# A change to a kernel

A Trainium2 kernel in Tile for eight cores. Each change is traced through the code before it is run; then its result is given, and at the end why.

## The inputs

From the reference program:

~~~python
kernel_name = 'mk_decoder_preln_d1_seqx_r4_562931'
~~~

The reference program's inputs, by name, type and shape, before any split over the cores:

~~~text
x: bfloat16 [16, 256, 256]
ctx_512: bfloat16 [16, 256, 128]
L0_attn_Wq: bfloat16 [256, 256]
L0_attn_Wk: bfloat16 [256, 256]
L0_attn_Wv: bfloat16 [256, 256]
L0_attn_lambda_params: bfloat16 [4]
L0_attn_g1: bfloat16 [256]
L0_attn_g2: bfloat16 [16]
L0_attn_g3: bfloat16 [256]
L0_attn_W1: bfloat16 [256, 256]
L0_attn_W2: bfloat16 [256, 256]
L0_xattn_Wq: bfloat16 [256, 256]
L0_xattn_bq: bfloat16 [256]
L0_xattn_Wk: bfloat16 [128, 256]
L0_xattn_bk: bfloat16 [256]
L0_xattn_Wv: bfloat16 [128, 256]
L0_xattn_bv: bfloat16 [256]
L0_ffn_wi: bfloat16 [1024, 256]
L0_ffn_bi: bfloat16 [1024]
L0_ffn_wo: bfloat16 [256, 1024]
L0_ffn_bo: bfloat16 [256]
L0_ffn_lora_A: bfloat16 [8, 16, 256]
L0_ffn_lora_B: bfloat16 [8, 1024, 16]
L0_ffn_gate_w: bfloat16 [8, 256]
L0_ffn_gate_b: bfloat16 [8]
~~~

## The kernel

This version passes the check below.

~~~python
import numpy as np
import ml_dtypes
from concourse import mybir
import concourse.bass as bass
from concourse.libnrt import PhysicalAddress, get_dma_mask_from_physical, logical_to_physical_core_id
BF = mybir.dt.bfloat16
F32 = mybir.dt.float32
ALU = mybir.AluOpType
ACTF = mybir.ActivationFunctionType
AX = mybir.AxisListType
EPS = float(np.finfo(np.float32).eps)
SCALE = 1.0 / float(np.sqrt(128.0))
def input_shard_spec():
    c = ("core_a", "core_b", "hbm")
    return {"x": (c, None, None), "ctx_512": (c, None, None)}
NENG = 8
ORDER = """
M0 UN3 UN2 SQ3 UN0 SS3 SQ2 UN1 SS2 SQ0 BP SS0 SQ1 SS1 V0 RL RE BE Y1 Y3 SP1 C0 Y0 VE0 Y2 PS M1 S23
S22 V1 TL1 S21 TE1 S20 UA2 UA3 TL0 AT3 PSE TE0 VE1 UA1 UA0 CH AT1 AT0 AT2 ME0 XA0 SP8 TT0 TT1 GP XA1
TD1 TD0 XA3 SP3 W11 ME1 W10 XA2 CL GE1 GE0 SP1 W22 W23 X12 LP W20 BB11 BN2 BB13 X13 BB00 BN3 XL2 W21
X10 XN2 XL3 BN0 X11 SP4 XT2 XL0 BN1 XY2 XN0 XN3 SP3 SC2 XL1 XT3 XN1 XT0 MX2 XY3 XY0 P2 SP2 SC3 RC2
PT2 XT1 MX3 SC0 PE2 XY1 P3 AV2 MX0 X22 PT3 SC1 PE3 RC3 ZB2 P0 AV3 MX1 PT0 RC0 P1 PE0 X23 ZL2 SP2 AV0
ZB3 PT1 BB12 ZN2 BB10 PE1 ZL3 X20 AV1 ZB0 ZT2 ZN3 ZE2 RC1 X21 ZL0 SP2 PU2 ZB1 ZT3 ZN0 ZE3 ZL1 SP2
PU3 WI16 ZN1 ZT0 WI12 RA1 ZE0 WI11 ZT1 WI13 ZE1 WI17 RB1 PU0 MK10 PU1 MK11 WI14 RA0 WI10 UP10 UP11
WI01 UE10 WI00 RB0 WI15 U017 U016 MK00 U014 U012 H013 U013 MK01 U011 U015 U010 UP00 H012 UP01 UE00
H010 UE01 SP1 U000 UE11 U001 BB02 H011 WI05 LD0 U005 UD14 UD10 UD12 UD17 UD15 UD16 UD13 H112 UD11
BB01 H113 WI03 U003 H000 WI02 HS13 U002 WI04 LD1 HS11 H001 U004 UD01 UD00 BB03 H002 HS10 WI06 U006
GT0 WI07 U007 UD03 HS00 UD02 UD05 UD04 WO10 H102 GT1 WO11 H003 HS12 WO12 WO13 HS01 WO14 WO15 HS02
WO16 WO17 UD07 UD06 MN2 WO00 H103 MN3 WO01 WO02 HS03 WO03 WO04 WO05 WO06 WO07 MN0 MN1
"""
PLACE = {}
for _e, _n in {
    'A': 'ZE0 ZE1 XY2 PE2 ZE2 XY3 PE3 ZE3 ME0 VE0 UE10 VE1 CH BE',
    'B': 'HS2 HS3',
    'D': 'XY0 PE0 XY1 PE1 ZN1 XN3 TD0 UE00 UE01 TD1 UE11 ME1 HS0 HS1',
    'G': 'XN0 ZN0 XN1 XN2 ZN2 ZN3',
}.items():
    PLACE.update((n, _e) for n in _n.split())
def _mask(src, dst):
    m = get_dma_mask_from_physical(src, dst)
    bits = [i for i in range(16) if m >> i & 1]
    assert len(bits) >= NENG, bits
    return sum(1 << i for i in bits[:NENG])
def _consts():
    p = np.arange(128)
    bf = np.zeros((128, 128 + 128 + 128 + 8), np.float32)
    bf[:, 0:128] = np.eye(128)
    for q in range(4):
        for d in range(16):
            for k in range(2):
                bf[32 * q + 16 + d, 128 + 32 * q + 16 * k + d] = 1.0
    bf[:, 256:384] = 1.0
    bf[:, 384:392] = np.arange(8)[None, :]
    f = np.zeros((128, 6), np.float32)
    for t in range(4):
        f[:, t] = ((p % 64) // 16) == t
    e = p % 16
    f[:, 4] = SCALE * (e < 8)
    f[:, 5] = -SCALE * (e >= 8)
    return bf.astype(ml_dtypes.bfloat16), f
def kernel(tc, ins, outs):
    nc = tc.nc
    PE, V, A, G, SP = nc.tensor, nc.vector, nc.scalar, nc.gpsimd, nc.sync
    cb_np, cf_np = _consts()
    cb_d = nc.inline_tensor(cb_np, name="cb_tab")
    cf_d = nc.inline_tensor(cf_np, name="cf_tab")
    with tc.sbuf_pool(name="w", bufs=1) as w, tc.sbuf_pool(name="s", bufs=2) as sp, tc.psum_pool(name="ps", bufs=7) as pp:
        def bank(dt=F32):
            return pp.tile([128, 512 if dt == F32 else 1024], dt, name="bk", tag="bk")
        spin_w = w.tile([128, 512], BF, name="spin_w")
        V.memset(spin_w[:], 0.0)
        spin_o = pp.tile([128, 512], F32, name="spin_o", bufs=1)
        def spin(n, cols=512):
            rhs = spin_w[:, 0:cols]
            for _ in range(n):
                PE.matmul(spin_o[:, 0 : rhs.shape[-1]], lhsT=spin_w[:, 0:128], rhs=rhs, start=True, stop=True)
        eps = w.tile([128, 4], F32, name="eps")
        for i, v in enumerate((1e-5 * EPS / (1.0 + EPS), 1e-5, 16 * EPS, 256 * EPS)):
            V.memset(eps[:, i : i + 1], v)
        LNEXP = "natural_log_exp_and_others"
        A.preload_act_table_set(LNEXP)
        x_t = w.tile([128, 4, 256], BF, name="x_t")
        xin = ins["x"][:, :, :].rearrange("b (h t) f -> t (b h) f", t=128)
        for b in range(2):
            SP.dma_start(out=x_t[:, 2 * b : 2 * b + 2, :], in_=xin[:, 2 * b : 2 * b + 2, :])
        cf = w.tile([128, 6], F32, name="cf")
        cb = w.tile([128, 392], BF, name="cb")
        SP.dma_start(out=cb[:], in_=cb_d[:, :])
        ident = cb[:, 0:128]
        sel = cb[:, 128:256]
        ones = cb[:, 256:384]
        iota8 = cb[:, 384:392]
        T = w.tile([128, 4, 32, 32], BF, name="T")
        G.memset(T[:, :, 16:32, 16:32], 0.0)
        def tload(name, rows, cols, key, src=None):
            t = w.tile([128, cols // 128, rows], BF, name=name)
            SP.dma_start_transpose(out=t[:], in_=src if src is not None else ins[key][:, :])
            return t
        def colload(name, key, n):
            t = w.tile([128, n], BF, name=name)
            SP.dma_start(out=t[:], in_=ins[key][:].rearrange("(c p) -> p c", p=128))
            return t
        def rowload(name, key, n):
            t = w.tile([1, n], BF, name=name)
            SP.dma_start(out=t[:], in_=ins[key][:].unsqueeze(0))
            return t
        def bload(name, key, n):
            t = w.tile([128, n], BF, name=name)
            SP.dma_start(out=t[:], in_=ins[key][:].unsqueeze(0).to_broadcast([128, n]))
            return t
        def load(name, key, shape):
            t = w.tile(shape, BF, name=name)
            SP.dma_start(out=t[:], in_=ins[key][:, :])
            return t
        g1c = colload("g1c", "L0_attn_g1", 2)
        Wn = []
        for nm in ("Wq", "Wk", "Wv"):
            t = w.tile([128, 2, 256], BF, name=nm + "n")
            SP.dma_start(out=t[:], in_=ins["L0_attn_" + nm][:, :].rearrange("(c p) f -> p c f", p=128))
            Wn.append(t)
        SP.dma_start(out=cf[:], in_=cf_d[:, :])
        lam = bload("lam", "L0_attn_lambda_params", 4)
        ctxT = tload("ctxT", 512, 128, None, ins["ctx_512"][:, :, :].rearrange("b k c -> (b k) c"))
        xWk = load("xWk", "L0_xattn_Wk", [128, 256])
        bkc = colload("bkc", "L0_xattn_bk", 2)
        xWqT = tload("xWqT", 256, 256, "L0_xattn_Wq")
        xWv = load("xWv", "L0_xattn_Wv", [128, 256])
        bqc = colload("bqc", "L0_xattn_bq", 2)
        bvr = rowload("bvr", "L0_xattn_bv", 256)
        g2b = bload("g2b", "L0_attn_g2", 16)
        g3b = bload("g3b", "L0_attn_g3", 256)
        W1T = tload("W1T", 256, 256, "L0_attn_W1")
        W2T = tload("W2T", 256, 256, "L0_attn_W2")
        AT = tload("AT", 128, 256, None, ins["L0_ffn_lora_A"][:, :, :].rearrange("e r d -> (e r) d"))
        gw = load("gw", "L0_ffn_gate_w", [8, 256])
        gbr = rowload("gbr", "L0_ffn_gate_b", 8)
        bir = w.tile([8, 128], BF, name="bir")
        SP.dma_start(out=bir[:], in_=ins["L0_ffn_bi"][:].rearrange("(f p) -> f p", p=128))
        bor = rowload("bor", "L0_ffn_bo", 256)
        indb = w.tile([8, 8, 256], BF, name="indb")
        G.tensor_copy(indb[:], ident[0:8, 0:8].unsqueeze(2).to_broadcast([8, 8, 256]))
        wiT = w.tile([128, 2, 1024], BF, name="wiT")
        for i in range(4):
            SP.dma_start_transpose(out=wiT[:, :, i * 256 : i * 256 + 256], in_=ins["L0_ffn_wi"][i * 256 : i * 256 + 256, :])
        Bn = w.tile([128, 8, 8, 16], BF, name="Bn")
        for i in range(4):
            SP.dma_start(out=Bn[:, 2 * i : 2 * i + 2].rearrange("p e j r -> p e (j r)"), in_=ins["L0_ffn_lora_B"][2 * i : 2 * i + 2, :, :].rearrange("e (p j) r -> p e (j r)", j=8))
        woT = w.tile([128, 8, 256], BF, name="woT")
        for i in range(4):
            SP.dma_start_transpose(out=woT[:, 2 * i : 2 * i + 2, :], in_=ins["L0_ffn_wo"][:, i * 256 : i * 256 + 256])
        g1f = w.tile([128, 2], F32, name="g1f")
        V.tensor_copy(g1f[:], g1c[:])
        lp = w.tile([128, 2], F32, name="lp")
        lam2 = lam[:].rearrange("p (a b) -> p a b", b=2)
        V.tensor_tensor(lp[:], lam2[:, :, 0], lam2[:, :, 1], ALU.mult)
        le = w.tile([128, 2], F32, name="le")
        A.activation(le[:], lp[:], ACTF.Exp)
        lmb = w.tile([128, 1], F32, name="lmb")
        V.scalar_tensor_tensor(lmb[:], le[:, 0:1], 0.2, le[:, 1:2], ALU.add, ALU.subtract)
        kvec = w.tile([128, 1], F32, name="kvec")
        V.scalar_tensor_tensor(kvec[:], cf[:, 5:6], lmb[:, 0:1], cf[:, 4:5], ALU.mult, ALU.add)
        def rsqrt(dst, src, eps_col, scale=1.0):
            A.activation(dst, src, ACTF.Ln, bias=eps[:, eps_col : eps_col + 1], scale=scale)
            A.activation(dst, dst, ACTF.Exp, scale=-0.5)
        def stats(src, eps):
            mv = w.tile([128, 2, 2], F32, name="mv", tag="mv", bufs=4)
            for q in range(2):
                st = w.tile([128, 6], F32, name="st", tag="st", bufs=4)
                V.bn_stats(st[:], src[:, q, :])
                V.bn_aggr(mv[:, q, :], st[:])
            rs = w.tile([128, 2], F32, name="rs", tag="rs", bufs=4)
            rsqrt(rs[:], mv[:, :, 1], eps)
            return mv, rs
        def norm_a(src, mv, rs):
            xn = w.tile([128, 2, 256], BF, name="xn", tag="xn", bufs=3)
            ps = bank(BF)
            pv = ps[:].rearrange("p (c t) -> p c t", c=2)
            nb = w.tile([128, 1], F32, name="nb", tag="nb", bufs=4)
            V.scalar_tensor_tensor(nb[:], mv[:, 1, 0:1], -1.0, rs[:, 1:2], ALU.mult, ALU.mult)
            V.tensor_scalar(xn[:, 0, :], src[:, 0, :], mv[:, 0, 0:1], rs[:, 0:1], ALU.subtract, ALU.mult)
            A.activation(xn[:, 1, :], src[:, 1, :], ACTF.Identity, bias=nb[:], scale=rs[:, 1:2])
            for q in range(2):
                for c in range(2):
                    PE.transpose(pv[:, c, q * 128 : q * 128 + 128], xn[:, q, c * 128 : c * 128 + 128], ident)
            return pv, xn
        def norm_b(pv, name):
            xT = w.tile([128, 2, 256], BF, name=name, tag="xT", bufs=4)
            for c in range(2):
                V.tensor_scalar(xT[:, c, :], pv[:, c, 0:256], g1f[:, c : c + 1], None, ALU.mult)
            return xT
        st1 = [stats(x_t[:, 2 * b : 2 * b + 2, :], 0) for b in range(2)]
        def attn_w(i):
            t = w.tile([128, 2, 256], BF, name="WT%d" % i)
            ps = bank(BF)
            for c in range(2):
                for e in range(2):
                    PE.transpose(ps[:, c * 256 + e * 128 : c * 256 + e * 128 + 128], Wn[i][:, e, c * 128 : c * 128 + 128], ident)
            if i == 1:
                V.tensor_copy(t[:].rearrange("p c e -> p (c e)"), ps[:, 0:512])
            else:
                A.activation(t[:].rearrange("p c e -> p (c e)"), ps[:, 0:512], ACTF.Copy)
            return t
        spin(70, 16)
        spin(4)
        WqT = attn_w(0)
        WkT = attn_w(1)
        xTs, pn = [], []
        with tc.high_priority():
            pn.append(norm_a(x_t[:, 0:2, :], *st1[0])[0])
            xTs.append(norm_b(pn[0], "xT"))
        WvT = attn_w(2)
        pn.append(norm_a(x_t[:, 2:4, :], *st1[1])[0])
        xTs.append(norm_b(pn[1], "xT"))
        ET = mybir.EngineType
        pqk, pvs, mns, exs = {}, {}, {}, {}
        def qkv(q):
            ps = pqk[q] = bank()
            pv_ = pvs[q] = bank()
            lt = [xTs[q // 2][:, c, (q % 2) * 128 : (q % 2) * 128 + 128] for c in range(2)]
            for i, wt in enumerate((WqT, WkT)):
                for c in range(2):
                    PE.matmul(ps[:, i * 256 : i * 256 + 256], lhsT=lt[c], rhs=wt[:, c, :], start=(c == 0), stop=(c == 1))
            for c in range(2):
                PE.matmul(pv_[:, 0:256], lhsT=lt[c], rhs=WvT[:, c, :], start=(c == 0), stop=(c == 1))
        def elu_min(q, eng):
            mns[q] = sp.tile([128, 512], F32, name="mn", bufs=3), eng
            if eng is V:
                V.tensor_scalar(mns[q][0][:], pqk[q][:], 0.0, None, ALU.min)
            else:
                A.activation(mns[q][0][:], pqk[q][:], ACTF.Relu, scale=-1.0)
        def elu_exp(q):
            mn, eng = mns[q]
            exs[q] = sp.tile([128, 512], F32, name="ex", bufs=3)
            A.activation(exs[q][:], mn[:], ACTF.Exp, scale=1.0 if eng is V else -1.0)
        def elu_out(q):
            V.scalar_tensor_tensor(
                T[:, q, :, 0:16],
                exs[q][:].rearrange("p (h e) -> p h e", e=16),
                -1.0,
                pqk[q][:].rearrange("p (h e) -> p h e", e=16),
                ALU.add,
                ALU.max,
            )
        def v_out(q):
            A.activation(T[:, q, 0:16, 16:32], pvs[q][:, 0:256].rearrange("p (h e) -> p h e", e=16), ACTF.Copy)
        bkf = w.tile([128, 2], F32, name="bkf")
        kT = w.tile([128, 2, 512], BF, name="kT")
        def ctx_k(c):
            ps = bank()
            PE.matmul(ps[:], lhsT=xWk[:, c * 128 : c * 128 + 128], rhs=ctxT[:, 0, :], start=True, stop=True)
            A.activation(kT[:, c, :], ps[:], ACTF.Identity, bias=bkf[:, c : c + 1])
        with tc.manual_schedule(engines={ET.Activation, ET.PE, ET.DVE}):
            qkv(0)
            elu_min(0, V)
            v_out(0)
            qkv(1)
            elu_min(1, V)
            elu_exp(0)
            v_out(1)
            qkv(2)
            elu_min(2, V)
            elu_exp(1)
            v_out(2)
            elu_out(0)
            elu_exp(2)
            qkv(3)
            elu_min(3, A)
            elu_out(1)
            elu_exp(3)
            elu_out(2)
            v_out(3)
            elu_out(3)
            V.tensor_copy(bkf[:], bkc[:])
            spin(60, 16)
            for c in range(2):
                ctx_k(c)
        QV = w.tile([128, 128, 16], BF, name="QV")
        KZ = w.tile([128, 128, 16], BF, name="KZ")
        for half in range(2):
            pL = [bank(BF) for k in range(2)]
            for k in range(2):
                for hh in range(8):
                    for q in range(4):
                        PE.transpose(pL[k][32 * q : 32 * q + 32, hh * 128 : hh * 128 + 128], T[:, q, 16 * k + half * 8 + hh, :], ident, tile_position=(0, 32 * q))
            for dst, src, sc in ((QV, pL[0], None), (KZ, pL[1], kvec)):
                for th, eng in ((0, A), (1, V)):
                    o = dst[:, 64 * th : 64 * th + 64, half * 8 : half * 8 + 8]
                    i_ = src[:].rearrange("p (h t) -> p t h", t=128)[:, 64 * th : 64 * th + 64, :]
                    if eng is A:
                        A.activation(o, i_, ACTF.Copy, scale=1.0 if sc is None else sc[:, 0:1])
                    elif sc is None:
                        V.tensor_copy(o, i_)
                    else:
                        V.tensor_scalar(o, i_, sc[:, 0:1], None, ALU.mult)
        QVf = QV[:].rearrange("p t h -> p (t h)")
        KZf = KZ[:].rearrange("p t h -> p (t h)")
        VT = w.tile([128, 16, 128], BF, name="VT")
        for hf in range(2):
            pvt = bank(BF)
            for i in range(8):
                tb = hf * 8 + i
                PE.transpose(pvt[:, i * 128 : i * 128 + 128], QVf[:, tb * 128 : tb * 128 + 128], ident)
            A.activation(VT[:, hf * 8 : hf * 8 + 8, :].rearrange("p a b -> p (a b)"), pvt[:], ACTF.Copy)
        AL = w.tile([128, 128, 16], BF, name="AL")
        ALv = AL[:].rearrange("p (tb j t) h -> p tb j (t h)", j=2, t=4)
        mask = cf[:, 0:4].unsqueeze(1).unsqueeze(3).to_broadcast([128, 8, 4, 16])
        Sm = {}
        def score_block(hf, q):
            ps = bank()
            for i in range(8):
                for j in range(2):
                    g = (hf * 8 + i) * 2 + j
                    PE.matmul(
                        ps[64 * j : 64 * j + 64, i * 64 : i * 64 + 64],
                        lhsT=KZf[32 * q : 32 * q + 32, g * 64 : g * 64 + 64],
                        rhs=QVf[32 * q : 32 * q + 32, g * 64 : g * 64 + 64],
                        start=True, stop=True, tile_position=(32 * q, 64 * j),
                    )
            sm = sp.tile([128, 512], BF, name="sm", tag="sm", bufs=8)
            smv = sm[:].rearrange("p (g t h) -> p g t h", t=4, h=16)
            psv = ps[:].rearrange("p (g t h) -> p g t h", t=4, h=16)
            if q == 2:
                for t in range(4):
                    A.activation(smv[:, :, t, :], psv[:, :, t, :], ACTF.Copy, scale=cf[:, t : t + 1])
            else:
                V.tensor_tensor(smv, psv, mask, ALU.mult)
            Sm[hf, q] = sm
        def av_block(hf):
            pj = [bank(), bank()]
            for q in range(4):
                for i in range(8):
                    for j in range(2):
                        PE.matmul(
                            pj[j][32 * q : 32 * q + 32, i * 64 : i * 64 + 64],
                            lhsT=VT[64 * j : 64 * j + 64, hf * 8 + i, 32 * q : 32 * q + 32],
                            rhs=Sm[hf, q][64 * j : 64 * j + 64, i * 64 : i * 64 + 64],
                            start=True, stop=True, tile_position=(64 * j, 32 * q),
                        )
            A.activation(ALv[:, hf * 8 : hf * 8 + 8, 0, :], pj[0][:].rearrange("p (g c) -> p g c", c=64), ACTF.Copy)
            V.tensor_copy(ALv[:, hf * 8 : hf * 8 + 8, 1, :], pj[1][:].rearrange("p (g c) -> p g c", c=64))
        M = w.tile([128, 2, 512], BF, name="M")
        chi = w.tile([1, 512], BF, name="chi")
        clo = w.tile([1, 512], BF, name="clo")
        vv = w.tile([128, 4, 256], BF, name="vv")
        psM, psV = {}, {}
        def ctx_M(c):
            ps = bank()
            psM[c] = ps
            for e in range(2):
                PE.matmul(ps[:], lhsT=xWqT[:, e, c * 128 : c * 128 + 128], rhs=kT[:, e, :], start=(e == 0), stop=(e == 1))
        def ctx_v(k2):
            ps = bank()
            psV[k2] = ps
            for kk in range(2):
                kc = k2 * 2 + kk
                o = ps[:, kk * 256 : kk * 256 + 256]
                PE.matmul(o, lhsT=ctxT[:, 0, kc * 128 : kc * 128 + 128], rhs=xWv[:], start=True, stop=False)
                PE.matmul(o, lhsT=ones[0:1, :], rhs=bvr[:], start=False, stop=True)
        AG = w.tile([128, 2, 136], BF, name="AG")
        BT = w.tile([128, 1024], BF, name="BT")
        Bj = w.tile([128, 8, 128], BF, name="Bj")
        bo2 = w.tile([1, 2, 256], BF, name="bo2")
        G.tensor_scalar(bo2[:], bor[:].unsqueeze(1).to_broadcast([1, 2, 256]), 2.0, None, ALU.mult)
        G.tensor_copy(AG[:, :, 0:128], AT[:])
        G.tensor_copy(Bj[:].rearrange("p j (e r) -> p e j r", r=16), Bn[:])
        at = w.tile([128, 4, 256], BF, name="at")
        xa = w.tile([128, 4, 256], F32, name="xa")
        atT = w.tile([128, 2, 512], BF, name="atT")
        x1 = w.tile([128, 4, 256], F32, name="x1")
        x2 = w.tile([128, 4, 256], F32, name="x2")
        g316 = w.tile([128, 256], BF, name="g316")
        V.tensor_scalar(g316[:], g3b[:], 16.0, None, ALU.mult)
        gx = w.tile([128, 32], F32, name="gx")
        V.memset(gx[:, 0:16], 1.0)
        V.tensor_scalar(gx[:, 16:32], g2b[:], 0.8 * 4.0, None, ALU.mult)
        sel4 = w.tile([128, 128], BF, name="sel4")
        V.tensor_tensor(sel4[:].rearrange("p (q c) -> p q c", c=32), sel.rearrange("p (q c) -> p q c", c=32), gx[:].unsqueeze(1).to_broadcast([128, 4, 32]), ALU.mult)
        R = {}
        def tl(name, shape, dt=F32, tag=None, bufs=4):
            t = sp.tile(shape, dt, name=tag or name, tag=tag or name, bufs=bufs)
            R[name] = t
            return t
        def evac(n, o, i_):
            if PLACE[n] == "A":
                A.activation(o, i_, ACTF.Copy)
            else:
                V.tensor_copy(o, i_)
        def col(name, q, shape=None):
            key = "%s%d" % (name, q // 2)
            if key not in R:
                tl(key, shape, F32, name, 2)
            return R[key]
        def heads(i):
            return R["py%d" % i][:].rearrange("p (h q k d) -> p h q k d", h=4, q=4, k=2)
        def o_UN(i):
            R["py%d" % i] = bank()
            for hh in range(4):
                PE.matmul(R["py%d" % i][:, hh * 128 : hh * 128 + 128], lhsT=AL[:, :, 4 * i + hh], rhs=sel4[:], start=True, stop=True)
        def o_SQ(i):
            A.activation(tl("sq%d" % i, [128, 4, 4, 16], F32, "sq")[:], heads(i)[:, :, :, 0, :], ACTF.Square)
        ss = w.tile([128, 16, 4], F32, name="ss")
        rr = w.tile([128, 16, 4], F32, name="rr")
        y2 = w.tile([128, 4, 256], BF, name="y2")
        y2v = y2[:].rearrange("p q (h d) -> p h q d", d=16)
        def o_SS(i):
            V.tensor_reduce(ss[:, 4 * i : 4 * i + 4, :], R["sq%d" % i][:], AX.X, ALU.add)
        def o_RL():
            A.activation(rr[:], ss[:], ACTF.Ln, bias=eps[:, 2:3])
        def o_RE():
            A.activation(rr[:], rr[:], ACTF.Exp, scale=-0.5)
        def o_Y(i):
            hs = slice(4 * i, 4 * i + 4)
            V.tensor_tensor(y2v[:, hs], heads(i)[:, :, :, 1, :], rr[:, hs, :].unsqueeze(3).to_broadcast([128, 4, 4, 16]), ALU.mult)
        def o_S2(q):
            A.activation(tl("s2j%d" % q, [128, 256], F32, "s2j", 2)[:], y2[:, q, :], ACTF.Square, accum_out=col("s2", q, [128, 2])[:, q % 2 : q % 2 + 1])
        def o_TL(b):
            A.activation(col("r2", 2 * b, [128, 2])[:], R["s2%d" % b][:], ACTF.Ln, bias=eps[:, 3:4])
        def o_TE(b):
            A.activation(R["r2%d" % b][:], R["r2%d" % b][:], ACTF.Exp, scale=-0.5)
        def o_UA(q):
            V.tensor_scalar(tl("u%d" % q, [128, 256], BF, "u1")[:], g316[:], R["r2%d" % (q // 2)][:, q % 2 : q % 2 + 1], 1.0, ALU.mult, ALU.add)
        def o_AT(q):
            V.tensor_tensor(at[:, q, :], y2[:, q, :], R["u%d" % q][:], ALU.mult)
        def o_XA(q):
            G.tensor_tensor(xa[:, q, :], x_t[:, q, :], at[:, q, :], ALU.add)
        def o_TT(b):
            pv = R["tt%d" % b] = bank(BF)[:, 0:512].rearrange("p (c t) -> p c t", c=2)
            for qq in range(2):
                for c in range(2):
                    PE.transpose(pv[:, c, qq * 128 : qq * 128 + 128], at[:, 2 * b + qq, c * 128 : c * 128 + 128], ident)
        def o_TD(b):
            evac("TD%d" % b, atT[:, :, b * 256 : b * 256 + 256], R["tt%d" % b])
        def o_W1(b):
            ps = R["w1%d" % b] = bank()
            for c in range(2):
                for e in range(2):
                    PE.matmul(ps[:, c * 256 : c * 256 + 256], lhsT=W1T[:, e, c * 128 : c * 128 + 128], rhs=atT[:, e, b * 256 : b * 256 + 256], start=(e == 0), stop=(e == 1))
        def o_GE(b):
            A.activation(tl("hT%d" % b, [128, 2, 256], BF, "hT", 2)[:].rearrange("p c t -> p (c t)"), R["w1%d" % b][:], ACTF.Gelu)
        def o_GP():
            A.preload_act_table_set("gelu_and_others")
        def o_LP():
            A.preload_act_table_set(LNEXP)
        def o_W2(q):
            ps = R["w2%d" % q] = bank()
            for c in range(2):
                PE.matmul(ps[:, 0:256], lhsT=R["hT%d" % (q // 2)][:, c, (q % 2) * 128 : (q % 2) * 128 + 128], rhs=W2T[:, c, :], start=(c == 0), stop=(c == 1))
        def o_X1(q):
            V.tensor_tensor(x1[:, q, :], R["w2%d" % q][:, 0:256], xa[:, q, :], ALU.add)
        def ln_b(k, q, src):
            s6 = tl("st" + k + str(q), [128, 6], F32, "st")
            V.bn_stats(s6[:], src)
            V.bn_aggr(tl("mv" + k + str(q), [128, 2], F32, "mv_")[:], s6[:])
        def ln_l(k, q):
            rsqrt(tl("rs" + k + str(q), [128, 1], F32, "rs_")[:], R["mv" + k + str(q)][:, 1:2], 1)
        def ln_n(n, k, q, src):
            mv, rs = R["mv" + k + str(q)], R["rs" + k + str(q)]
            xn = tl("xn" + k + str(q), [128, 256], BF, "xnt")
            if PLACE[n] == "A":
                nb = tl("nb" + k + str(q), [128, 1], F32, "nb_")
                V.scalar_tensor_tensor(nb[:], mv[:, 0:1], -1.0, rs[:], ALU.mult, ALU.mult)
                A.activation(xn[:], src, ACTF.Identity, bias=nb[:], scale=rs[:])
            else:
                (G if PLACE[n] == "G" else V).tensor_scalar(xn[:], src, mv[:, 0:1], rs[:], ALU.subtract, ALU.mult)
        def ln_t(k, q):
            pv = R["lt" + k + str(q)] = bank(BF)[:, 0:256].rearrange("p (c t) -> p c t", c=2)
            for c in range(2):
                PE.transpose(pv[:, c, :], R["xn" + k + str(q)][:, c * 128 : c * 128 + 128], ident)
        def o_BN(q):
            ln_b("x", q, x1[:, q, :])
        def o_XL(q):
            ln_l("x", q)
        def o_XN(q):
            ln_n("XN%d" % q, "x", q, x1[:, q, :])
        def o_XT(q):
            ln_t("x", q)
        def o_XY(q):
            evac("XY%d" % q, tl("yT%d" % q, [128, 2, 128], BF, "yT")[:], R["ltx%d" % q])
        def o_SC(q):
            b = q // 2
            o = R["sc%d" % q] = bank()[:, 0:256]
            PE.matmul(o, lhsT=ones[0:1, :], rhs=chi[:, b * 256 : b * 256 + 256], start=True, stop=False)
            PE.matmul(o, lhsT=ones[0:1, :], rhs=clo[:, b * 256 : b * 256 + 256], start=False, stop=False)
            for c in range(2):
                PE.matmul(o, lhsT=R["yT%d" % q][:, c, :], rhs=M[:, c, b * 256 : b * 256 + 256], start=False, stop=(c == 1))
        def o_MX(q):
            V.tensor_reduce(tl("mx%d" % q, [128, 1], F32, "mx")[:], R["sc%d" % q], AX.X, ALU.max, negate=True)
        def o_P(q):
            A.activation(tl("P%d" % q, [128, 256], BF, "P")[:], R["sc%d" % q], ACTF.Exp, bias=R["mx%d" % q][:], accum_out=tl("sm%d" % q, [128, 1], F32, "sm_")[:])
        def o_PT(q):
            pt = R["pt%d" % q] = bank(BF)[:, 0:256].rearrange("p (k t) -> p k t", k=2)
            for kc in range(2):
                PE.transpose(pt[:, kc, :], R["P%d" % q][:, kc * 128 : kc * 128 + 128], ident)
        def o_PE(q):
            evac("PE%d" % q, tl("PT%d" % q, [128, 2, 128], BF, "PT")[:], R["pt%d" % q])
        def o_RC(q):
            V.reciprocal(R["sm%d" % q][:], R["sm%d" % q][:])
        def o_AV(q):
            o = R["av%d" % q] = bank()[:, 0:256]
            for kc in range(2):
                PE.matmul(o, lhsT=R["PT%d" % q][:, kc, :], rhs=vv[:, 2 * (q // 2) + kc, :], start=(kc == 0), stop=(kc == 1))
        def o_X2(q):
            V.scalar_tensor_tensor(x2[:, q, :], R["av%d" % q], R["sm%d" % q][:], x1[:, q, :], ALU.mult, ALU.add)
        def o_ZB(q):
            ln_b("z", q, x2[:, q, :])
        def o_ZL(q):
            ln_l("z", q)
        def o_ZN(q):
            ln_n("ZN%d" % q, "z", q, x2[:, q, :])
        def o_ZT(q):
            ln_t("z", q)
        def zT(b):
            if "zT%d" % b not in R:
                tl("zT%d" % b, [128, 2, 256], BF, "zT", 2)
            return R["zT%d" % b]
        def o_ZE(q):
            evac("ZE%d" % q, zT(q // 2)[:, :, (q % 2) * 128 : (q % 2) * 128 + 128], R["ltz%d" % q])
        def o_C0():
            psc = R["c"] = bank()
            for e in range(2):
                PE.matmul(psc[0:1, :], lhsT=bqc[:, e : e + 1], rhs=kT[:, e, :], start=(e == 0), stop=(e == 1))
        def o_CH():
            evac("CH", chi[:], R["c"][0:1, :])
        def o_CL():
            V.tensor_tensor(clo[:], R["c"][0:1, :], chi[:], ALU.subtract)
        def o_M(c):
            ctx_M(c)
        def o_ME(c):
            evac("ME%d" % c, M[:, c, :], psM[c][:])
        def o_V(k2):
            ctx_v(k2)
        def o_VE(k2):
            evac("VE%d" % k2, vv[:, 2 * k2 : 2 * k2 + 2, :].rearrange("p a b -> p (a b)"), psV[k2][:])
        def o_BP():
            psb = R["bt"] = bank(BF)
            for j in range(8):
                PE.transpose(psb[:, j * 128 : j * 128 + 128], Bj[:, j, :], ident)
        def o_BE():
            evac("BE", BT[:].rearrange("q (p j) -> q j p", j=8), R["bt"][:].rearrange("q (j p) -> q j p", j=8))
        def o_PS():
            psg = R["g"] = bank(BF)
            for c in range(2):
                PE.transpose(psg[:, c * 8 : c * 8 + 8], gw[0:8, c * 128 : c * 128 + 128], ident[0:8, 0:8])
        def o_PSE():
            V.tensor_copy(AG[:, :, 128:136], R["g"][:, 0:16].rearrange("p (c e) -> p c e", c=2))
        def o_PU(q):
            b, qq = q // 2, q % 2
            if qq == 0:
                R["pu%d" % b] = bank()
            pu = R["pu%d" % b]
            for c in range(2):
                PE.matmul(pu[:, qq * 256 : qq * 256 + 136], lhsT=zT(b)[:, c, qq * 128 : qq * 128 + 128], rhs=AG[:, c, :], start=(c == 0), stop=False, skip_group_check=True)
            PE.matmul(pu[:, qq * 256 + 128 : qq * 256 + 136], lhsT=ones[0:1, :], rhs=gbr[:], start=False, stop=True, skip_group_check=True)
        def puv(b):
            return R["pu%d" % b][:].rearrange("p (q e) -> p q e", q=2)
        def o_RA(b):
            lg = tl("lg%d" % b, [128, 2, 8], F32, "lg", 2)
            V.tensor_copy(lg[:], puv(b)[:, :, 128:136])
            m8 = tl("m8%d" % b, [128, 2, 8], F32, "m8", 2)
            i8 = tl("i8%d" % b, [128, 2, 8], mybir.dt.uint32, "i8", 2)
            for q in range(2):
                V.max(m8[:, q, :], lg[:, q, :])
            for q in range(2):
                V.max_index(i8[:, q, :], m8[:, q, :], lg[:, q, :])
            V.tensor_tensor(tl("ld%d" % b, [128, 2, 8], F32, "ld", 2)[:], m8[:], m8[:, :, 0:1].to_broadcast([128, 2, 8]), ALU.subtract)
            V.tensor_copy(tl("id%d" % b, [128, 2, 2], F32, "idf", 2)[:], i8[:, :, 0:2])
        def o_LD(b):
            A.activation(R["ld%d" % b][:], R["ld%d" % b][:], ACTF.Exp)
        def o_RB(b):
            oh = tl("oh%d" % b, [128, 2, 2, 8], F32, "oh", 2)
            for k in range(2):
                V.tensor_tensor(oh[:, k], iota8.unsqueeze(1).to_broadcast([128, 2, 8]), R["id%d" % b][:, :, k : k + 1].to_broadcast([128, 2, 8]), ALU.is_equal)
            V.tensor_tensor(oh[:, 1], oh[:, 1], oh[:, 0], ALU.subtract)
        def o_MK(b, k):
            if k == 0:
                tl("um%d" % b, [128, 2, 2, 128], BF, "um", 2)
            V.tensor_tensor(R["um%d" % b][:, k].rearrange("p q (e r) -> p q e r", r=16), puv(b)[:, :, 0:128].rearrange("p q (e r) -> p q e r", r=16), R["oh%d" % b][:, k].unsqueeze(3).to_broadcast([128, 2, 8, 16]), ALU.mult)
        def o_UP(b, k):
            if k == 0:
                R["put%d" % b] = bank(BF)
            for q in range(2):
                PE.transpose(R["put%d" % b][:, k * 256 + q * 128 : k * 256 + q * 128 + 128], R["um%d" % b][:, k, q, :], ident)
        def o_UE(b, k):
            if k == 0:
                tl("uT%d" % b, [128, 2, 256], BF, "uT", 2)
            evac("UE%d%d" % (b, k), R["uT%d" % b][:, k, :], R["put%d" % b][:, k * 256 : k * 256 + 256])
        def o_GT(b):
            ld = R["ld%d" % b]
            den = tl("den%d" % b, [128, 2], F32, "den", 2)
            gate = tl("gate%d" % b, [128, 2], F32, "gate", 2)
            V.tensor_reduce(den[:], ld[:], AX.X, ALU.add)
            V.tensor_tensor(gate[:], ld[:, :, 0], ld[:, :, 1], ALU.add)
            V.reciprocal(den[:], den[:])
            V.tensor_tensor(gate[:], gate[:], den[:], ALU.mult)
        def wi(b, f):
            return R["wi%d%d" % (b, f // 2)][:, (f % 2) * 256 : (f % 2) * 256 + 256]
        def o_BB(b, g):
            o = R["wi%d%d" % (b, g)] = bank()
            PE.matmul(o[:], lhsT=bir[:], rhs=indb[:, 2 * g : 2 * g + 2, :].rearrange("f a t -> f (a t)"), start=True, stop=False, skip_group_check=True)
        def o_WI(b, f):
            for c in range(2):
                PE.matmul(wi(b, f), lhsT=wiT[:, c, f * 128 : f * 128 + 128], rhs=zT(b)[:, c, :], start=False, stop=False, skip_group_check=True)
        def o_U0(b, f):
            PE.matmul(wi(b, f), lhsT=BT[:, f * 128 : f * 128 + 128], rhs=R["uT%d" % b][:, 0, :], start=False, stop=True, skip_group_check=True)
        def o_H0(b, g):
            A.activation(tl("h0%d%d" % (b, g), [128, 512], BF, "h0", 6)[:], R["wi%d%d" % (b, g)][:], ACTF.Relu)
        def o_UD(b, f):
            PE.matmul(wi(b, f), lhsT=BT[:, f * 128 : f * 128 + 128], rhs=R["uT%d" % b][:, 1, :], start=False, stop=True, skip_group_check=True)
        def o_H1(b, g):
            A.activation(tl("h1%d%d" % (b, g), [128, 512], BF, "h1", 4)[:], R["wi%d%d" % (b, g)][:], ACTF.Relu)
        def o_HS(b, g):
            p = PLACE["HS%d" % g]
            if "hs%d" % b not in R:
                tl("hs%d" % b, [128, 8, 256], BF, "hs", 2)
            o = R["hs%d" % b][:, 2 * g : 2 * g + 2, :].rearrange("p a t -> p (a t)")
            h0 = R["h0%d%d" % (b, g)][:]
            if p == "D":
                V.scalar_tensor_tensor(o, R["wi%d%d" % (b, g)][:], 0.0, h0, ALU.max, ALU.add)
            else:
                (G if p == "G" else V).tensor_tensor(o, h0, R["h1%d%d" % (b, g)][:], ALU.add)
        def o_WO(b, f):
            if f == 0:
                R["po%d" % b] = bank()
                PE.matmul(R["po%d" % b][:], lhsT=ones[0:1, :], rhs=bo2[:].rearrange("o q f -> o (q f)"), start=True, stop=False, skip_group_check=True)
            for qq in range(2):
                PE.matmul(R["po%d" % b][:, qq * 256 : qq * 256 + 256], lhsT=R["hs%d" % b][:, f, qq * 128 : qq * 128 + 128], rhs=woT[:, f, :], start=False, stop=(f == 7), skip_group_check=True)
        mines = {}
        def o_MN(q):
            mines[q] = sp.tile([128, 256], BF, name="mine", bufs=4)
            V.scalar_tensor_tensor(mines[q][:], R["po%d" % (q // 2)][:, (q % 2) * 256 : (q % 2) * 256 + 256], R["gate%d" % (q // 2)][:, q % 2 : q % 2 + 1], x2[:, q, :], ALU.mult, ALU.add)
        STEPS = dict(SP=spin, AT=o_AT, AV=o_AV, BE=o_BE, BN=o_BN, BP=o_BP, C0=o_C0, CH=o_CH, CL=o_CL, GE=o_GE, GP=o_GP, GT=o_GT, H0=o_H0, H1=o_H1, HS=o_HS, LD=o_LD, LP=o_LP, M=o_M, ME=o_ME, MK=o_MK, MN=o_MN, MX=o_MX, P=o_P, BB=o_BB, PE=o_PE, PS=o_PS, PSE=o_PSE, PT=o_PT, PU=o_PU, RA=o_RA, RB=o_RB, RC=o_RC, RE=o_RE, RL=o_RL, S2=o_S2, SC=o_SC, SQ=o_SQ, SS=o_SS, TD=o_TD, TE=o_TE, TL=o_TL, TT=o_TT, U0=o_U0, UA=o_UA, UD=o_UD, UE=o_UE, UN=o_UN, UP=o_UP, V=o_V, VE=o_VE, W1=o_W1, W2=o_W2, WI=o_WI, WO=o_WO, X1=o_X1, X2=o_X2, XA=o_XA, XL=o_XL, XN=o_XN, XT=o_XT, XY=o_XY, Y=o_Y, ZB=o_ZB, ZE=o_ZE, ZL=o_ZL, ZN=o_ZN, ZT=o_ZT)
        every = w.tile([128, 8, 4, 256], BF, name="every")
        ov = outs[0][:, :, :].rearrange("(r b) (h t) f -> t r (b h) f", r=8, t=128)
        with tc.manual_schedule(engines={ET.Activation, ET.PE, ET.DVE}):
            for hf in range(2):
                for q in range(4):
                    score_block(hf, q)
            for hf in range(2):
                av_block(hf)
            for tok in ORDER.split():
                cut = next(c for c in range(len(tok), 0, -1) if tok[:c] in STEPS)
                STEPS[tok[:cut]](*[int(c) for c in tok[cut:]])
        with tc.collective(replica_groups=[list(range(8))], shared_outs=[every[:]], sems=4) as cc:
            def gather(k, q, mine):
                (A if k > 1 else SP).dma_start(out=ov[:, 0, q], in_=mine[:])
                for arm in tc.SwitchCoreId([ET.Pool, ET.SP], n=128):
                    r = arm.logical % 8
                    if r == 0:
                        if k == 0:
                            cc.wait_entry_barrier(synchronizes=[every[:]])
                        cc.wait_inc(cc.sems[q], 7 * NENG, acquire=[every[:, :, q, :]])
                        SP.dma_start(out=ov[:, 1:8, q], in_=every[:, 1:8, q])
                    else:
                        src = int(arm) % 128
                        dst = logical_to_physical_core_id(arm.logical - r, arm.node_id_4)
                        pa = PhysicalAddress.from_phys(dst, node_id=arm.node_id_4)
                        cc.remote_dma(every[:, r, q, :], mine[:], remote_sem=cc.sems[q], pid=pa.pnc, routing_id=pa.rid, dma_engine_mask=_mask(src, dst))
            for k, q in enumerate(mines):
                gather(k, q, mines[q])
~~~

## The check

Each version is built for the chip and then run in the instruction-level simulator with its race detector on. The run must end, and the outputs must be finite and agree with the reference within bounds. A version can fail by a data race, a semaphore race, a deadlock, NaN or inf, wrong values, a read of memory that it has not written, or a refusal by the build. The simulator fills memory that was never written with NaN and refuses most reads of bytes that still belong to an earlier tile. Tile gives a tile its slot at its first write; tiles of one tag take their slots in the order in which the code first writes them, while other ready work may be reordered; a deadlock over slots is found when the kernel is built. The race detector takes semaphore waits and drains, with what follows from them, as order. Queue order serves between TensorE's matmuls and transposes, except in the row-tile case below; on another engine it does not order a compute instruction's write after an earlier compute instruction's read, whatever the distance. It also counts as data races, when nothing orders them, two engines on one PSUM bank and 32-partition quadrant, reads included; two matmuls from different row tiles of one tiling mode into one bank and quadrant; and two Pool instructions in which different Q7 cores both read or both write the same 16 partitions, the cores being counted from each operand's start partition. A wait on an engine's compute instruction covers its earlier compute instructions. Most reads of SBUF or PSUM bytes last written under another tensor's name are refused, padding included.

## Change 1, to the kernel above

~~~diff
--- before.py
+++ after.py
@@ -136,18 +136,16 @@
         gbr = rowload("gbr", "L0_ffn_gate_b", 8)
         bir = w.tile([8, 128], BF, name="bir")
         SP.dma_start(out=bir[:], in_=ins["L0_ffn_bi"][:].rearrange("(f p) -> f p", p=128))
-        bor = rowload("bor", "L0_ffn_bo", 256)
+        bor = w.tile([1, 2, 256], BF, name="bor")
+        SP.dma_start(out=bor[:], in_=ins["L0_ffn_bo"][:].unsqueeze(0).unsqueeze(0).to_broadcast([1, 2, 256]))
+        twos = w.tile([1, 128], BF, name="twos")
+        G.memset(twos[:], 2.0)
         indb = w.tile([8, 8, 256], BF, name="indb")
         G.tensor_copy(indb[:], ident[0:8, 0:8].unsqueeze(2).to_broadcast([8, 8, 256]))
-        wiT = w.tile([128, 2, 1024], BF, name="wiT")
-        for i in range(4):
-            SP.dma_start_transpose(out=wiT[:, :, i * 256 : i * 256 + 256], in_=ins["L0_ffn_wi"][i * 256 : i * 256 + 256, :])
         Bn = w.tile([128, 8, 8, 16], BF, name="Bn")
-        for i in range(4):
-            SP.dma_start(out=Bn[:, 2 * i : 2 * i + 2].rearrange("p e j r -> p e (j r)"), in_=ins["L0_ffn_lora_B"][2 * i : 2 * i + 2, :, :].rearrange("e (p j) r -> p e (j r)", j=8))
-        woT = w.tile([128, 8, 256], BF, name="woT")
-        for i in range(4):
-            SP.dma_start_transpose(out=woT[:, 2 * i : 2 * i + 2, :], in_=ins["L0_ffn_wo"][:, i * 256 : i * 256 + 256])
+        SP.dma_start(out=Bn[:].rearrange("p e j r -> p e (j r)"), in_=ins["L0_ffn_lora_B"][:, :, :].rearrange("e (p j) r -> p e (j r)", j=8))
+        wiT = tload("wiT", 1024, 256, "L0_ffn_wi")
+        woT = tload("woT", 256, 1024, "L0_ffn_wo")
         g1f = w.tile([128, 2], F32, name="g1f")
         V.tensor_copy(g1f[:], g1c[:])
         lp = w.tile([128, 2], F32, name="lp")
@@ -358,11 +356,7 @@
                 PE.matmul(o, lhsT=ones[0:1, :], rhs=bvr[:], start=False, stop=True)
         AG = w.tile([128, 2, 136], BF, name="AG")
         BT = w.tile([128, 1024], BF, name="BT")
-        Bj = w.tile([128, 8, 128], BF, name="Bj")
-        bo2 = w.tile([1, 2, 256], BF, name="bo2")
-        G.tensor_scalar(bo2[:], bor[:].unsqueeze(1).to_broadcast([1, 2, 256]), 2.0, None, ALU.mult)
         G.tensor_copy(AG[:, :, 0:128], AT[:])
-        G.tensor_copy(Bj[:].rearrange("p j (e r) -> p e j r", r=16), Bn[:])
         at = w.tile([128, 4, 256], BF, name="at")
         xa = w.tile([128, 4, 256], F32, name="xa")
         atT = w.tile([128, 2, 512], BF, name="atT")
@@ -534,7 +528,7 @@
         def o_BP():
             psb = R["bt"] = bank(BF)
             for j in range(8):
-                PE.transpose(psb[:, j * 128 : j * 128 + 128], Bj[:, j, :], ident)
+                PE.transpose(psb[:, j * 128 : j * 128 + 128], Bn[:, :, j, :], ident)
         def o_BE():
             evac("BE", BT[:].rearrange("q (p j) -> q j p", j=8), R["bt"][:].rearrange("q (j p) -> q j p", j=8))
         def o_PS():
@@ -621,7 +615,7 @@
         def o_WO(b, f):
             if f == 0:
                 R["po%d" % b] = bank()
-                PE.matmul(R["po%d" % b][:], lhsT=ones[0:1, :], rhs=bo2[:].rearrange("o q f -> o (q f)"), start=True, stop=False, skip_group_check=True)
+                PE.matmul(R["po%d" % b][:], lhsT=twos[:], rhs=bor[:].rearrange("o q f -> o (q f)"), start=True, stop=False, skip_group_check=True)
             for qq in range(2):
                 PE.matmul(R["po%d" % b][:, qq * 256 : qq * 256 + 256], lhsT=R["hs%d" % b][:, f, qq * 128 : qq * 128 + 128], rhs=woT[:, f, :], start=False, stop=(f == 7), skip_group_check=True)
         mines = {}
~~~

### Trace

1. Hunks in order.
 - Hunk 1a: `bor` becomes a `[1, 2, 256]` tile filled by a broadcast DMA. `twos`, `[1, 128]` BF, is new and is set by `G.memset`.
 - Hunk 1b: the four-piece loads of `wiT`, `Bn` and `woT` become one DMA each, with `Bn` now ahead of `wiT`.
 - Hunk 2: `Bj` and `bo2` go, with their two Pool instructions.
 - Hunk 3: `o_BP` transposes `Bn[:, :, j, :]` instead of `Bj[:, j, :]`.
 - Hunk 4: the opening matmul of `o_WO` takes `twos` and `bor` instead of `ones[0:1, :]` and `bo2`.
 - No PSUM tag, semaphore or `ORDER` token changes.

2. Does the new `bor` hold both copies? The source `[256]` passes through two `unsqueeze(0)` to `[1, 1, 256]`, then broadcasts to `[1, 2, 256]` with step 0 on the middle dim. The destination elements are 512 distinct ones, each named once. The DMA page of the Trainium skill allows a source to repeat and forbids only a repeating destination. The load stays BF to BF on SP, so no cast is asked of HWDGE. Both halves are written before the matmul, under the name `bor`.

3. Is the bias value unchanged? Before, `bo2` = 2·bo in BF16 and the stationary operand was 1. Now the stationary operand is 2.0 and the moving operand is bo. Doubling is exact in both forms. The contraction has K=1 at partition 0 for both operands, since `twos` is `[1, 128]` and `bor` is `[1, 2, 256]`. The output is `po`, 128 partitions by 512 columns, exactly one F32 bank, with `start=True` as before. `rearrange("o q f -> o (q f)")` is contiguous, 512 elements. `G.memset(twos[:], 2.0)` writes all 128 elements, and Tile supplies the Pool-to-PE dependency through that tile. The values close.

4. Does the single transpose for `wiT` place the same bytes? `tload("wiT", 1024, 256, ...)` makes `[128, 256 // 128, 1024]` = `[128, 2, 1024]`.
 - Old piece i=0 wrote rows 0..255 into columns 0..255. Piece i=3 wrote rows 768..1023 into columns 768..1023.
 - The whole form gives `wiT[p, c, row] = wi[row, c*128 + p]`, the same for every i.
 - `o_WI` reads `wiT[:, c, f*128 : f*128+128]`; at f=7 that is columns 896..1023, inside the tile.

5. And `woT`? `tload("woT", 256, 1024, ...)` makes `[128, 8, 256]`. Old piece i=1 took columns 256..511 into chunks 2 and 3; the whole form gives chunk c columns c*128.., so chunks 2 and 3 again hold 256..511. The last piece gives chunks 6 and 7, columns 768..1023. The dtype is 2 bytes, the row counts 1024 and 256 are multiples of 16, the destination is SBUF, and the issue is from SP. All transposes come from one SP stream, so the two-stream corruption warning on the DMA page is not met by this change.

6. Does the single `Bn` load keep its map? The destination is `p e (j r)` = `[128, 8, 128]`; the source is `e (p j) r -> p e (j r)` with j=8, r=16. For p=0, e=0 the run is rows 0..7 of expert 0, 128 contiguous elements. For p=127, e=7 it is rows 1016..1023 of expert 7. There are 1024 runs of 256 bytes over 16 engines, 64 each, far below 65,535. The partition stays in dim 0. The load closes.

7. Does removing `Bj` and `bo2` orphan a wait or a reader? `Bj` was read only in `o_BP`, and `bo2` only in `o_WO`; both reads are rewritten. The Pool neighbours become the `AG` copy alone, still on `AT`. Each tile in `w` has its own name with one slot, so no slot is freed or awaited differently. `BP` sits early in the PE order and now waits for the `Bn` DMA. That DMA depends on nothing the PE produces, so no cycle forms. Space falls: `Bj` was 2048 bytes a partition and `bo2` 1024, against 512 more for `bor` and 256 for `twos`.

8. Are the values of the new transpose right? `Bn` is `[128, 8, 8, 16]`, so `Bn[:, :, j, :]` has shape `[128, 8, 16]`: e steps 128 elements, r steps 1. Flattened, column e*16 + r of partition p is the old `Bj[p, j, e*16 + r]`. For j=0 the element offsets are 0..15, 128..143, up to 896..911; for j=7 they start at 112 and end at 1023. The result in `psb[:, j*128 : j*128+128]` would be row (e, r), column p, as before.

9. Is that operand legal for the TensorE? This is the question of the hunk.
 - In `out = in.T @ identity` the data takes the stationary place. The code agrees: the `T` transposes place a 32-column input in 32 output partitions with `tile_position=(0, 32 * q)`, so the input's columns are array columns.
 - The new stationary operand therefore has two free dims, 8 steps of 128 and 16 steps of 1, and they cannot merge, since 16·1 is not 128.
 - Every other stationary operand printed has one free step: `AL[:, :, 4 * i + hh]` steps 16 over 128 columns, and `KZf`, `VT`, `wiT` and `gw` slices step 1.

10. Does a page settle it? The TensorE page of the Trainium skill describes the fast weight load, taken for 128 columns of a non-FP32 dtype: the weight is split into four chunks of 32 columns, with a range given for one column step, and the step between chunks computed as `-(32*step)`. Here there are 128 BF16 columns, so that path applies. A 32-column chunk would cover two e blocks, 0..15 and 128..143, which no single step describes. The skill does not say outright that a two-step stationary operand is refused, but its account has room for one column step only. The removed `Bj` did precisely the job of packing these columns to one step.

11. Could it fail another way? A shape check in the transpose call, comparing a `[128, 8, 16]` input with a `[128, 128]` output, would also be met while building. That check is not printed, so whether free dims are flattened first is unknown. If the operand is taken as a general access pattern, step 8 shows the values match.

12. Weighing: loads, bias, order and space all hold. No new race arises, because Tile supplies the dependencies of PE on the new loads and on `twos` through their tiles; PE still writes `psb` alone and the order of PE, ACT and DVE tokens is untouched. The single exposed place is `PE.transpose(..., Bn[:, :, j, :], ident)`, a stationary operand with two unmergeable free steps. The forecast is a refusal by the build there, with a fair chance that the pattern is accepted and the version passes.

Verdict before the run: the build refuses it (chance of passing: 42 in 100).

### Result

The version was refused by the build.

~~~text
AssertionError: matmul: the stationary operand (lhsT) lowers to [[1024, 128], [128, 8], [1, 16]], which must be a [K, M] pattern with exactly one free dimension (got 3 dims including the partition dim); slice or rearrange lhsT so its free dims merge (the compiler back end: "RHS AP can only have one free dimension")
~~~

## Trying a fix

Steps 9 and 10 found it: in [[1024, 128], [128, 8], [1, 16]] the last two pairs are the e and r steps of `Bn[:, :, j, :]` in `o_BP`. The repair must pack those columns to one step, so `Bj` and its Pool copy return.

~~~diff
--- before.py
+++ after.py
@@ -357,5 +357,7 @@
         AG = w.tile([128, 2, 136], BF, name="AG")
         BT = w.tile([128, 1024], BF, name="BT")
+        Bj = w.tile([128, 8, 128], BF, name="Bj")
         G.tensor_copy(AG[:, :, 0:128], AT[:])
+        G.tensor_copy(Bj[:].rearrange("p j (e r) -> p e j r", r=16), Bn[:])
         at = w.tile([128, 4, 256], BF, name="at")
         xa = w.tile([128, 4, 256], F32, name="xa")
@@ -529,5 +531,5 @@
             psb = R["bt"] = bank(BF)
             for j in range(8):
-                PE.transpose(psb[:, j * 128 : j * 128 + 128], Bn[:, :, j, :], ident)
+                PE.transpose(psb[:, j * 128 : j * 128 + 128], Bj[:, j, :], ident)
         def o_BE():
             evac("BE", BT[:].rearrange("q (p j) -> q j p", j=8), R["bt"][:].rearrange("q (j p) -> q j p", j=8))
~~~

`Bj[:, j, :]` is 128 columns at step 1, the form that the first version built. Its 2048 bytes a partition fitted before beside the larger tiles. The Pool copies start at partition 0 on both sides, so each core keeps its own partitions. The merged loads and the `twos` matmul stay. They were not run before; a limit on the whole transposes of `wiT` and `woT` is the main risk, and it is small. Chance of passing: 91 in 100.

The patched version passed the check.

The run confirms that the packed operand builds and that the merged loads, the broadcast `bor` and `twos` pass together; no run tested any of them alone, and the patched version was not run on a chip. The patch cures the fault for the check. It gives up the removal of `Bj` and its Pool copy. Space still falls by 256 bytes a partition against the first version. The load of `Bn` is another place to mend: its destination could be laid out with j before e, so that each transpose reads 128 packed columns without a Pool copy. That was not run.

## Why change 1 failed

The rule comes from the message: a stationary operand must be a `[K, M]` pattern with exactly one free dimension, and a transpose's data is that operand. Two free dims would serve only if the outer step were 16·1 = 16. Before the change the Pool copy into `Bj` did the packing, so that each transpose read one free run; correct values alone do not make the operand legal. The first trip, j = 0, already breaks the rule.

On a chip. The build refuses this version, so no program exists and nothing reaches a chip.

The trace in hindsight. The forecast was right, and by the true cause. Steps 8 and 9 decided it, and their arithmetic recounts correctly. Step 10 drew the rule from the fast weight load's single column step, which only suggested it; the message states it. Step 11's doubt, whether the pattern might be "taken as a general access pattern", is settled: it is not. Its other guess, a comparison of the input's shape with the output's, is not what fired. One remark in step 7 is false: not every tile in `w` has its own name with one slot, since `mv`, `st`, `rs`, `nb`, `xn` and `xT` share tags with three or four slots. `Bj` and `bo2` did have one slot each, so that step's conclusion stands. The loads, `twos` and `bor` of steps 2 to 6 stand unchanged in the patched version, which passed.

To carry over. When a packing copy is removed and a matmul or transpose reads the unpacked tile directly, write out the stationary operand's steps and counts: outside the FP8 DoubleRow modes, its free dims must merge into one, however correct the values would be.
